# A change to a kernel

A Trainium2 kernel in raw Bass. Each change is traced through the code before it is run; then its result is given, and at the end why.

## The inputs

From the reference program:

~~~python
kernel_name = 'mk_seq_postln_d1_jaxref_r4_234f24'
~~~

The reference program's inputs, by name, type and shape:

~~~text
L0_attn_x: float32 [8, 512, 256]
L0_attn_Wq: float32 [256, 256]
L0_attn_Wk: float32 [256, 256]
L0_attn_Wv: float32 [256, 512]
L0_attn_Wg: float32 [256, 512]
L0_attn_Wo: float32 [512, 256]
L0_attn_gn_weight: float32 [128]
L0_ffn_w_gate: int32 [768, 256]
L0_ffn_w_up: int32 [768, 256]
L0_ffn_w_down: int32 [256, 768]
~~~

## The kernel

This version passes the check below. Parts that the changes do not touch are left out, as marked.

~~~python
from contextlib import ExitStack
import numpy as np
import concourse.bass as bass
from concourse import mybir
F32 = mybir.dt.float32
F32R = mybir.dt.float32r
I32 = mybir.dt.int32
ALU = mybir.AluOpType
ACT = mybir.ActivationFunctionType
P = 128
D = 256
KD = D // P
H = 4
DK = 64
DV = 128
V = H * DV
HID = 768
HB = HID // P
SEQ = 512
TS = SEQ // P
EPS = 1e-5
ROPE_BASE = 10000.0
SCALE = float(np.float32(1.0 / 127.0))
X1T_LAG, DOWN_LAG = 3, 6
WARM_UP = 8
FFN_LAG = 4
NATURAL = 2 * TS
FFN_PARTS = 6
# ... lines 29 to 48 left out
def build_block(nc, xT, x, w_proj, w_o, gn, w_ffn, rope, rope_by_row, out):
    tokens = x.shape[0]
    NT = tokens // P
    NSEQ = NT // TS
    LAST = NT + DOWN_LAG + 2
    FIRST_LOOP = 3
    with ExitStack() as ctx:
        def sb(name, shape, dt=F32):
            return ctx.enter_context(nc.sbuf_tensor(name, shape, dt))
        def bank(name):
            return ctx.enter_context(nc.psum_tensor(name, [P, 512], F32))
        def sem(name):
            return ctx.enter_context(nc.semaphore(name))
        NF = KD * 2 * HID + HB * D
        NFP = FFN_PARTS
        LINE = 16
# ... lines 65 to 69 left out
        v_sb = sb("v_sb", [P, 2, V])
# ... lines 71 to 105 left out
        eps = sb("eps", [P, H])
        half_neg = sb("half_neg", [P, H])
# ... lines 108 to 119 left out
        mv2 = sb("mv2", [P, 2, 2])
        ve2 = sb("ve2", [P, 2, 1])
        rs2 = sb("rs2", [P, 2, 1])
        wp_raw = wf_int[:, 0:3 * KD * 512].bitcast(F32).rearrange("p (c k n) -> p c k n", c=3, k=KD)
        z2 = wo_raw[:, 0:2, :]
        act_g, h_full, x2, x1_late = (
            wf_int[:, c * 512:(c + n) * 512].bitcast(F32).rearrange("p (r n) -> p r n", r=rings)
            for c, n, rings in ((0, 1, 2), (1, 1, 2), (2, 1, 2), (3, 2, 4)))
        def ffn_part(c):
            return slice(c * NF // NFP, (c + 1) * NF // NFP)
        def ffn_kept(c):
            shift = 3 * LINE if c * NF // NFP >= KD * 2 * HID else 0
            return slice(c * NF // NFP + shift, (c + 1) * NF // NFP + shift)
        def gate_up(w, k, kind, hb):
            at = (k * 2 + kind) * HID + hb * P
            return w[:, at:at + P]
        def down_w(w, hb):
            at = KD * 2 * HID + 3 * LINE + hb * D
            return w[:, at:at + D]
# ... lines 139 to 164 left out
        o_done, state_done = sem("o_done"), sem("state_done")
        state_half, state_kept = sem("state_half"), sem("state_kept")
        squared, ms_ready, rms_ready, y_ready = sem("squared"), sem("ms_ready"), sem("rms_ready"), sem("y_ready")
        yT_done, yT_high, yT_split = sem("yT_done"), sem("yT_high"), sem("yT_split")
        wo_done, z1_ready, z1_stats, z1_moments = sem("wo_done"), sem("z1_ready"), sem("z1_stats"), sem("z1_moments")
        z1_var, z1_rstd, x1_ready = sem("z1_var"), sem("z1_rstd"), sem("x1_ready")
        x1T_done, x1T_high, x1T_split = sem("x1T_done"), sem("x1T_high"), sem("x1T_split")
        x1_kept = sem("x1_kept")
        ffn_done = [sem(f"ffn_done{j}") for j in range(3)]
        silu_done = [sem(f"silu_done{j}") for j in range(3)]
        h_ready = [sem(f"h_ready{j}") for j in range(3)]
        h_high = [sem(f"h_high{j}") for j in range(3)]
        h_split = [sem(f"h_split{j}") for j in range(3)]
        down_done, z2_ready, z2_stats, z2_moments = sem("down_done"), sem("z2_ready"), sem("z2_stats"), sem("z2_moments")
        z2_var, z2_rstd, x2_ready = sem("z2_var"), sem("z2_rstd"), sem("x2_ready")
        stored = [sem(f"stored{r}") for r in range(2)]
        def half(h):
            return slice((h % 2) * DK, (h % 2 + 1) * DK)
        def head_bank(n, a):
            return b_ffn[a] if is_slot(n, 1) else b_head[a]
        def update_bank(s, t, j):
            return b_state[:, 0:2 * DV] if j == 0 else x1_bank(s, t)[:, 256:256 + 2 * DV]
        def scores_of(n, h):
            return head_bank(n, h % 2)[:, (h // 2) * P:(h // 2 + 1) * P]
        def o_of(n, h):
            return head_bank(n, h % 2)[:, 256 + (h // 2) * DV:256 + (h // 2 + 1) * DV]
        def exists(n, lo=0):
            return not isinstance(n, int) or lo <= n < NT
        def is_slot(s, n):
            return isinstance(s, int) and s == n
        def ffn_slot(s):
            return not isinstance(s, int) or FFN_LAG <= s < NT + FFN_LAG
        def states_to(q, t):
            return 3 * q + min(t + 1, TS - 1)
        def halves_to(n, q, t):
            return states_to(q, t) - (0 if is_slot(n, 0) else 1)
        def row_bank(t, k):
            return b_rows[(5 * t + k) % 2]
        def without_down(s):
            return isinstance(s, int) and s <= DOWN_LAG
        def natural(s):
            return isinstance(s, int) and s < NATURAL
        def q_block(t):
            return ((t + 1) // 2 % 2, 0) if t % 2 else (t // 2, 1)
        def gate_first(s, t):
            return not natural(s) and t != 1
        def has_q(s, t):
            return t % 2 == 0 or exists(s + 1)
        def qk_bank(s, t):
            return row_bank(t, 0 if natural(s) else 2)
        def v_bank(s, t):
            if not natural(s):
                return row_bank(t, 0)
            return b_ffn[1] if is_slot(s, 0) else row_bank(t, 1 if without_down(s) else 2)
        def g_bank(s, t):
            return b_ffn[0] if is_slot(s, 0) else row_bank(t, 3)
        def wo_bank(s, t):
            return b_rows[1] if is_slot(s, NT) else b_rows[0] if is_slot(s, NT + 1) else row_bank(t, 4)
        def down_bank(s, t):
            if isinstance(s, int) and s >= NT - 1:
                return b_rows[(1, 0, 1, 0, 1, 0, 1)[s - NT + 1]]
            return row_bank(t + 1, 1)
        def x1_bank(s, t):
            return b_state if isinstance(s, int) and s >= NT else b_ffn[(3 * t) % 2]
        def walk_and_drain(eng, slot, drain):
            for s in range(FIRST_LOOP * TS):
                slot(s, s // TS, s % TS, s + 2 < NT)
            with eng.Fori(FIRST_LOOP, NSEQ - 1) as q:
                for t in range(TS):
                    slot(TS * q + t, q, t, True)
            for s in range(NT - TS, NT):
                slot(s, s // TS, s % TS, s + 2 < NT)
            drain()
        def back(q, t, lag):
            d = t - lag
            return q + d // TS, d % TS
        block = ctx.enter_context(nc.Block())
        @block.sync
        def _(sp):
            def load_xT(pair, ring):
                sp.dma_start(xT_raw[:, ring], xT[bass.ds(pair * P, P), :].rearrange("p (k n) -> p k n", k=KD)).then_inc(xT_in[ring], 16)
            def load_x(pair, ring):
                rows = x[bass.ds(pair * 2 * P, 2 * P), :].rearrange("(a p) d -> p a d", p=P)
                sp.dma_start(x_sb[:, 2 * ring:2 * ring + 2, :], rows).then_inc(x_in[ring], 16)
            def load_w_proj(c):
                for k in range(KD):
                    sp.dma_start(wp_raw[:, c, k], w_proj[c, k]).then_inc(wp_in[KD * c + k], 16)
            load_xT(0, 0)
            load_w_proj(0)
            load_w_proj(1)
            load_w_proj(2)
            sp.dma_start(rope_sb[:, 0], rope[0]).then_inc(rope_in[0], 16)
            sp.dma_start(rope_sb[:, 1], rope[1]).then_inc(rope_in[1], 16)
            load_xT(1, 1)
            sp.dma_start(wo_raw[:], w_o).then_inc(wo_in, 16)
            sp.dma_start(gn_sb[:], gn).then_inc(gn_in, 16)
            load_x(0, 0)
            sp.wait_ge(wp_split, 3 * KD)
            for c in range(NFP):
                if c == 1:
                    sp.wait_ge(xT_split, 2)
                    load_xT(2, 0)
                if c == 2:
                    sp.dma_start(rope_sb[:, 2], rope[2]).then_inc(rope_in[2], 16)
                sp.dma_start(wf_int[:, ffn_part(c)], w_ffn[c]).then_inc(wf_in[c], 16)
            sp.dma_start(rope_sb[:, 3], rope[3]).then_inc(rope_in[3], 16)
            load_x(1, 1)
            for r in range(2):
                sp.dma_start(rope_q[:, r], rope_by_row[r]).then_inc(rope_q_in[r], 16)
            def slot(s, q, t):
                ring = t // 2
                pair = 2 * q + t // 2 + 2
                if natural(s) and t % 2 == 1 and not is_slot(s, 1):
                    sp.wait_ge(xT_split, s + 1)
                    load_xT(pair, ring)
                if not natural(s) and t % 2 == 0 and (not isinstance(s, int) or 2 * pair < NT):
                    sp.wait_ge(xT_split, s + 2)
                    load_xT(pair, ring)
                m = s - 3
                if t % 2 == 0 and exists(m) and (not isinstance(s, int) or m + 4 < NT):
                    qm, tm = back(q, t, 3)
                    sp.wait_ge(z1_ready, m + 1)
                    load_x(2 * qm + tm // 2 + 2, tm // 2)
                n = s - DOWN_LAG - 2
                if exists(n):
                    tn = back(q, t, DOWN_LAG + 2)[1]
                    sp.wait_ge(x2_ready, n + 1)
                    sp.dma_start(out[bass.ds(n * P, P), :], x2[:, tn % 2, :]).then_inc(stored[tn % 2], 16)
            def drain():
                for s in range(NT, LAST):
                    slot(s, s // TS, s % TS)
                for r in range(2):
                    sp.wait_ge(stored[r], 16 * (NT // 2))
            walk_and_drain(sp, lambda s, q, t, ahead: slot(s, q, t), drain)
        @block.tensor
        def _(pe):
            def wait_bank(s, k, stages):
                n, banks = len(stages), 2 if len(stages) == len(row_stages) else 1
                for d in range(banks, 6 * n, banks):
                    back_slots, stage = divmod(k - d, n)
                    lag, read = stages[stage]
                    m = s + back_slots - lag
                    if exists(m):
                        pe.wait_ge(read, m + 1)
                        return
            row_stages = [(0, v_copied), (DOWN_LAG + 1, z2_ready), (0, rot_parts), (0, g_gated), (2, z1_ready)]
            first_row_stages = [row_stages[2], row_stages[1], row_stages[0], *row_stages[3:]]
            turn_stages = [(2, yT_split), (0, qkT_kept)]
            def split_product(dst, stat, mov, begun=False, more=False, last_waits=None):
                n = len(stat)
                for i in range(n):
# ... lines 316 to 338 left out
            def turn_qk(s, q, t):
                if exists(s):
                    pe.wait_ge(rotated, s + 1)
                    wait_bank(s, 1, turn_stages)
                    for b in range(0 if natural(s) else 2, 4):
                        mm = pe.transpose(b_turn[:, b * P:(b + 1) * P], qk[:, t % 2, b * P:(b + 1) * P], ident[:])
                    mm.then_inc(qkT_done, 1)
            def project(s, q, t, c, done):
# ... lines 347 to 389 left out
                mm.then_inc(done, 1)
            def query_block(dst, pair, block, last_waits=None):
                stat = [(wp_hi[:, 0, k, block * P:(block + 1) * P], wp_lo[:, 0, k, block * P:(block + 1) * P])
                        for k in range(KD)]
                mov = [(xT_hi[:, pair, k, :], xT_lo[:, pair, k, :]) for k in range(KD)]
                return split_product(dst[:, 0:256], stat, mov, last_waits=last_waits)
            def keys_and_queries(s, q, t, last_waits=None):
                if not exists(s):
                    return
# ... lines 399 to 404 left out
                only_k = not has_q(s, t)
                mm = split_product(dst[:, 256:512], stat, mov, last_waits=last_waits if only_k else None)
                if has_q(s, t):
                    mm = query_block(dst, *q_block(t), None if is_slot(s, NATURAL) else last_waits)
                mm.then_inc(qk_done, 1)
                if is_slot(s, NATURAL):
# ... lines 411 to 435 left out
                def q_of(n, tn, h):
                    if natural(n):
                        return qkT[half(h), h // 2]
                    return qT[half(h), tn // 2, h // 2, (tn % 2) * P:(tn % 2 + 1) * P]
# ... lines 440 to 454 left out
            def turn_x1(s, q, t):
                n, tn = s - X1T_LAG, back(q, t, X1T_LAG)[1]
                if exists(n):
                    pe.wait_ge(x1_ready, n + 1)
                    if isinstance(s, int) and s >= NT:
                        pe.wait_ge(state_kept, 3 * NSEQ)
                        pe.wait_ge(x1T_split, n)
                    elif ffn_slot(s - 1):
# ... lines 463 to 469 left out
            def retain(s, q, t):
                n, (qn, tn) = s - 1, back(q, t, 1)
                if not exists(n):
                    return
                pe.wait_ge(masked, n + 1)
                pe.wait_ge(v_copied, n + 1)
                for h in range(H):
                    mm = pe.matmul(o_of(n, h), attn[:, h, :], v_sb[:, tn % 2, h * DV:(h + 1) * DV],
                                   start=False, stop=True, skip_group_check=True)
                mm.then_inc(o_done, 1)
            def update_state(s, q, t):
                n, tn = s - 1, back(q, t, 1)[1]
# ... lines 482 to 497 left out
            def turn_y(s, q, t):
                n = s - 2
                if exists(n):
                    pe.wait_ge(y_ready, n + 1)
                    wait_bank(s, 0, turn_stages)
                    if is_slot(s, NATURAL):
                        pe.wait_ge(q_first_copied, 1)
                    for h in range(H):
                        mm = pe.transpose(b_turn[:, h * P:(h + 1) * P], y[:, h * P:(h + 1) * P], ident[:])
                    mm.then_inc(yT_done, 1)
            def gate_up_block(s, q, t, j, wide, last_waits=None):
                if not ffn_slot(s):
                    return
                f, ring = s - FFN_LAG, ((t - FFN_LAG) // 2) % 2
                hb, dst = 3 * (t % 2) + j, b_ffn[(3 * t + j) % 2]
                if j == 0:
                    pe.wait_ge(x1T_split, s - 3 if isinstance(s, int) and s >= NT and t % 2 else s - 2)
                if j == 0 and not (isinstance(s, int) and s >= NT) and t > 0:
                    pe.wait_ge(state_half, halves_to(s - 1, q, t - 1))
# ... lines 517 to 560 left out
            def sum_wide():
                pe.wait_ge(low_squared, NFP)
                pe.wait_ge(x1T_split, 1)
                pe.matmul(b_ffn[1][:, 0:NFP], ones[:], wide_rows[:], start=True, stop=True).then_inc(wide_summed, 1)
            def warm(n):
                for _ in range(n):
                    pe.matmul(b_state[:, 0:P], ones[:], ones[:], start=True, stop=True)
            def first_projection(s, q, t):
                if natural(s):
                    project(s, q, t, 0, qk_done)
                else:
                    project(s, q, t, 1, v_done)
# ... lines 573 to 591 left out
            def to_outputs(s, q, t):
                if isinstance(s, int) and s <= FFN_LAG:
                    retain(s, q, t)
                    attention_out(s, q, t)
                else:
                    attention_out(s, q, t)
                    retain(s, q, t)
                if not is_slot(s, 0):
                    turn_qk(s, q, t)
            def slot(s, q, t, wide):
                if is_slot(s, FFN_LAG + 1):
                    gate_up_block(s - 1, q, t - 1, 0, wide)
                else:
                    first_projection(s, q, t)
                to_projections(s, q, t, wide)
                if not is_slot(s, NT - 1):
                    gate_up_block(s, q, t, 0, wide)
                    to_outputs(s, q, t)
            def drain(wide):
                last = (NT - 1, NSEQ - 1, TS - 1)
                at = lambda t: (NT + t, NSEQ, t)
                retain(*last)
                attention_out(*last)
                gate_up_block(*last, 0, wide)
                down(*last, wide, (0,), free=(z1_ready, NT - 2))
                turn_qk(*last)
                down(*last, wide, (1,))
                gate_up_block(*last, 1, wide)
                down(*last, wide, (2,), last_waits=lambda: free_heads(*at(0)))
                recall_and_score(*at(0))
                turn_y(*at(0))
                gate_up_block(*last, 2, wide)
                turn_x1(*at(0))
                retain(*at(0))
                attention_out(*at(0))
                down(*at(0), wide, (0,), free=(g_gated, NT))
                gate_up_block(*at(0), 0, wide)
                down(*at(0), wide, (1,))
                gate_up_block(*at(0), 1, wide)
                down(*at(0), wide, (2,))
                turn_y(*at(1))
                down(*at(1), wide, (0,), free=(z1_ready, NT - 1))
                gate_up_block(*at(0), 2, wide)
                turn_x1(*at(1))
                attention_out(*at(1))
                gate_up_block(*at(1), 0, wide)
                down(*at(1), wide, (1,))
                gate_up_block(*at(1), 1, wide)
                gate_up_block(*at(1), 2, wide)
                turn_x1(*at(2))
                down(*at(1), wide, (2,))
                down(*at(2), wide, (0,), free=(z1_ready, NT))
                gate_up_block(*at(2), 0, wide)
                gate_up_block(*at(2), 1, wide)
                down(*at(2), wide, (1,))
                gate_up_block(*at(2), 2, wide)
                gate_up_block(*at(3), 0, wide)
                down(*at(2), wide, (2,))
                gate_up_block(*at(3), 1, wide)
                gate_up_block(*at(3), 2, wide)
                down(*at(3), wide, (0, 1, 2), free=(z2_ready, NT - 4))
                down(*at(4), wide, (0, 1, 2), free=(z2_ready, NT - 3))
                down(*at(5), wide, (0, 1, 2), free=(z2_ready, NT - 2))
            def rest(wide):
                for s in range(FFN_LAG + 1, FIRST_LOOP * TS):
                    slot(s, s // TS, s % TS, wide)
                with pe.Fori(FIRST_LOOP, NSEQ - 1) as q:
                    for t in range(TS):
                        slot(TS * q + t, q, t, wide)
                for s in range(NT - TS, NT):
                    slot(s, s // TS, s % TS, wide)
                drain(wide)
# ... lines 664 to 681 left out
        def _(act):
            def split_xT(s, q, t):
                ring, at = t // 2, (t % 2) * P
                act.wait_ge(xT_in[ring], 16 * (q + 1))
                if exists(s - 4):
                    act.wait_ge(g_done, s - 3)
                act.copy(xT_hi[:, ring, :, at:at + P], xT_raw[:, ring, :, at:at + P]).then_inc(xT_high, 1)
            def keep_qk(s, q, t):
                n = s - 1
                if exists(n):
                    act.wait_ge(qkT_done, n + 1)
                    if exists(n - 1):
                        act.wait_ge(scores_done, n)
                    first = 0 if natural(n) else 2
                    act.copy(qkT[:, first:4], b_turn[:, first * P:512].rearrange("p (b n) -> p b n", n=P)).then_inc(
                        qkT_kept, 1)
            def turn_quarters(dst, src, a):
                low, high = slice(a * DK, a * DK + DK // 2), slice(a * DK + DK // 2, (a + 1) * DK)
                act.copy(dst[low], src[high, 0:256])
                return act.copy(dst[high], src[low, 0:256])
            def turn_q(s, q, t, a):
                if exists(s) and has_q(s, t):
                    if a == 0:
                        act.wait_ge(q_cosines, s - NATURAL + 1)
                        if not is_slot(s, NATURAL):
                            act.wait_ge(q_parts, s - 7)
                    last = turn_quarters(q_turn, qk_bank(s, t), a)
                    if a == 1:
                        last.then_inc(rot_parts, 1)
            def copy_first_q():
                act.wait_ge(q_first_done, 1)
                act.copy(q_first[:], b_turn[:, 0:256]).then_inc(q_first_copied, 1)
            def turn_first_q():
                act.wait_ge(q_first_copied, 1)
                turn_quarters(q_first_turn, q_first, 0)
                turn_quarters(q_first_turn, q_first, 1).then_inc(q_first_turned, 1)
            def keep_x1(s, q, t):
                n, tn = s - 4, back(q, t, 4)[1]
                if exists(n):
                    act.wait_ge(x1_ready, n + 1)
                    if is_slot(s, FFN_LAG):
                        act.wait_ge(low_squared, NFP - 2)
                    if exists(n - 4):
                        act.wait_ge(z2_ready, n - 3)
                    act.copy(x1_late[:, tn, :], x1[:, tn, :]).then_inc(x1_kept, 1)
            def copy_v(s, q, t):
                if exists(s):
                    act.wait_ge(v_done, s + 1)
                    if exists(s - 2):
                        act.wait_ge(o_done, s - 1)
                        act.wait_ge(state_done, states_to(*back(q, t, 2)))
                    act.copy(v_sb[:, t % 2], v_bank(s, t)[:]).then_inc(v_copied, 1)
            def split_x1T(s, q, t):
                n = s - X1T_LAG
                if exists(n):
                    ring, at = ((t - 3) // 2) % 2, ((t - 3) % 2) * P
                    act.wait_ge(x1T_done, n + 1)
                    if exists(n - 4):
                        act.wait_ge(ffn_done[2], n - 2 if (t - 3) % 2 == 0 else n - 3)
                    act.copy(x1T_hi[:, ring, :, at:at + P],
                             x1_bank(s, t)[:, 0:KD * P].rearrange("p (k n) -> p k n", k=KD)).then_inc(x1T_high, 1)
            def gate_v(s, q, t):
                if exists(s):
                    act.wait_ge(g_done, s + 1)
                    if exists(s - 2):
                        act.wait_ge(y_ready, s - 1)
                    act.activation(g_sb[:, t % 2], g_bank(s, t)[:], ACT.Silu).then_inc(g_gated, 1)
            def split_y(s, q, t):
                n = s - 2
                if exists(n):
                    act.wait_ge(yT_done, n + 1)
                    if exists(n - 1):
                        act.wait_ge(wo_done, n)
                    act.copy(yT_hi[:], b_turn[:]).then_inc(yT_high, 1)
            def mean_squares(s, q, t):
                n, tn = s - 1, back(q, t, 1)[1]
                if exists(n):
                    act.wait_ge(o_done, n + 1)
                    if exists(n - 2):
                        act.wait_ge(ms_ready, n - 1)
# ... lines 762 to 766 left out
            def gate(s, t, j):
                if not ffn_slot(s):
                    return
                u, f = (3 * t + j) % 2, s - FFN_LAG
                act.wait_ge(ffn_done[j], f + 1)
                if j == 2:
                    act.wait_ge(h_ready[0], f + 1)
                elif exists(f - 1):
                    act.wait_ge(h_ready[j + 1], f)
                act.activation(act_g[:, u], b_ffn[u][:, 0:256], ACT.Silu, scale=SCALE).then_inc(silu_done[j], 1)
            def split_h(s, t, j):
                if not ffn_slot(s):
                    return
                hb, u, f = 3 * (t % 2) + j, (3 * t + j) % 2, s - FFN_LAG
                act.wait_ge(h_ready[j], f + 1)
                if exists(f - 4):
                    act.wait_ge(down_done, f - 2 if t % 2 == 0 else f - 3)
                act.copy(h_hi[:, ((t - FFN_LAG) // 2) % 2, hb], h_full[:, u]).then_inc(h_high[j], 1)
            def split_ffn(c):
                act.wait_ge(wf_in[c], 16)
                act.copy(wf_hi[:, ffn_kept(c)], wf_int[:, ffn_part(c)]).then_inc(wf_high, 1)
            def sum_low_ffn(c):
                act.wait_ge(wf_split, c + 1)
                act.activation(wf_int[:, ffn_part(c)].bitcast(F32), wf_lo[:, ffn_kept(c)].bitcast(F32), ACT.Square,
                               accum_out=wide_rows[:, c:c + 1]).then_inc(low_squared, 1)
            act.wait_ge(filled, 1)
            act.activation(silu_first[:], half_neg[:, 0:1], ACT.Silu)
            def split_w_proj(c, k):
                act.wait_ge(wp_in[KD * c + k], 16)
                act.copy(wp_hi[:, c, k], wp_raw[:, c, k]).then_inc(wp_high, 1)
# ... lines 797 to 878 left out
            def slot(s, q, t, ahead):
                prev = (s - 1, *back(q, t, 1))
                if not natural(s):
                    steady_slot(s, q, t)
                    return
                if s <= FFN_LAG:
                    early_slot(s, q, t)
                    return
                if s == FFN_LAG + 1:
                    first_ffn_slot(s, q, t)
                    return
                mean_squares(*prev)
                keep_qk(s, q, t)
                gate(s - 1, t - 1, 1)
                split_h(s - 1, t - 1, 0)
                keep_x1(s, q, t)
                split_h(s - 1, t - 1, 1)
                split_xT(s + 2, *back(q, t, -2))
                copy_v(s, q, t)
                gate(s - 1, t - 1, 2)
                split_x1T(s, q, t)
                split_y(s, q, t)
                split_h(s - 1, t - 1, 2)
                gate_v(s, q, t)
                gate(s, t, 0)
            def drain():
                last = (NT - 1, NSEQ - 1, TS - 1)
                at = lambda t: (NT + t, NSEQ, t)
                keep_x1(*at(0))
                gate_v(*last)
                mean_squares(*last)
                gate(NT - 1, TS - 1, 0)
                keep_qk(*at(0))
                split_h(NT - 1, TS - 1, 0)
                gate(NT - 1, TS - 1, 1)
                split_y(*at(0))
                split_h(NT - 1, TS - 1, 1)
                split_x1T(*at(0))
                gate(NT - 1, TS - 1, 2)
                mean_squares(*at(0))
                split_h(NT - 1, TS - 1, 2)
                gate(NT, 0, 0)
                gate(NT, 0, 1)
                split_y(*at(1))
                split_h(NT, 0, 0)
                split_x1T(*at(1))
                gate(NT, 0, 2)
                keep_x1(*at(1))
                split_h(NT, 0, 1)
                gate(NT + 1, 1, 0)
                split_h(NT, 0, 2)
                split_h(NT + 1, 1, 0)
                gate(NT + 1, 1, 1)
                split_x1T(*at(2))
                gate(NT + 1, 1, 2)
                split_h(NT + 1, 1, 1)
                split_h(NT + 1, 1, 2)
                gate(NT + 2, 2, 0)
                gate(NT + 2, 2, 1)
                split_h(NT + 2, 2, 0)
                split_h(NT + 2, 2, 1)
                gate(NT + 2, 2, 2)
                gate(NT + 3, 3, 0)
                split_h(NT + 2, 2, 2)
                keep_x1(*at(2))
                split_h(NT + 3, 3, 0)
                keep_x1(*at(3))
                gate(NT + 3, 3, 1)
                gate(NT + 3, 3, 2)
                split_h(NT + 3, 3, 1)
                split_h(NT + 3, 3, 2)
            walk_and_drain(act, slot, drain)
        @block.vector
        def _(dve):
            def split_w_proj(c, k):
                dve.wait_ge(wp_high, KD * c + k + 1)
                dve.tensor_tensor(wp_lo[:, c, k], wp_raw[:, c, k], wp_hi[:, c, k].bitcast(F32),
                                  ALU.subtract).then_inc(wp_split, 1)
            def halves(ap):
                return ap.rearrange("p (c e f) -> p c e f", e=2, f=DK // 2)
            def split_ffn(c):
                part, kept = ffn_part(c), ffn_kept(c)
                dve.wait_ge(wf_high, c + 1)
                dve.tensor_tensor(wf_lo[:, kept], wf_int[:, part], wf_hi[:, kept].bitcast(F32),
                                  ALU.subtract).then_inc(wf_split, 1)
            def split_wo():
                dve.wait_ge(wo_scaled, 1)
                dve.tensor_copy(wo_hi[:], wo_raw[:]).then_inc(wo_high, 1)
                dve.wait_ge(wo_high, 1)
                dve.tensor_tensor(wo_lo[:], wo_raw[:], wo_hi[:].bitcast(F32), ALU.subtract).then_inc(wo_split, 1)
            def tell_wide():
                dve.wait_ge(wide_summed, 1)
                dve.tensor_scalar(wide_rows[:], b_ffn[1][:, 0:NFP], 0.0, None, ALU.not_equal, ALU.add,
                                  accum_out=wide_parts[:]).then_inc(wide_known, 1)
                dve.wait_ge(wide_known, 1)
                dve.tensor_copy(wide_flag[:], wide_parts[:]).then_inc(wide_known, 1)
            def moments_2(n, tn, waited=False):
                if exists(n):
                    if not waited:
                        dve.wait_ge(z2_stats, n + 1)
                    dve.bn_aggr(mv2[:, tn % 2], st2[:, tn % 2]).then_inc(z2_moments, 1)
            def rotate_cos(s, q, t):
                if exists(s):
                    dve.wait_ge(qk_done, s + 1)
                    if isinstance(s, int) and s < TS:
                        dve.wait_ge(rope_in[s], 16)
                    if exists(s - 1):
                        dve.wait_ge(rotated, s)
                    both = rope_sb[:, t, 0].unsqueeze(2).broadcast_to((P, 2 * H, 2, DK // 2))
                    dve.tensor_tensor(halves(rot_c[:]), halves(qk_bank(s, t)[:]), both, ALU.mult)
            def rotate_sin(s, q, t):
                if exists(s):
                    src, sin = halves(qk_bank(s, t)[:]), rope_sb[:, t, 1]
                    for e in range(2):
                        last = dve.tensor_tensor(halves(rot_s[:])[:, :, e], src[:, :, 1 - e], sin, ALU.mult)
                    last.then_inc(rot_parts, 1)
            def rotate(s, q, t):
                if exists(s):
                    dve.wait_ge(rot_parts, s + 1)
                    if exists(s - DOWN_LAG - 1):
                        dve.wait_ge(z2_stats, s - DOWN_LAG)
                    if exists(s - 2):
                        dve.wait_ge(qkT_done, s - 1)
# ... lines 1002 to 1018 left out
            def rotate_q(s, q, t):
                if exists(s) and has_q(s, t):
                    pair, block = q_block(t)
                    if is_slot(s, NATURAL) or is_slot(s, NATURAL + 1):
                        dve.wait_ge(rope_q_in[pair], 16)
                    dve.wait_ge(z2_stats, s - DOWN_LAG)
                    dve.tensor_tensor(rot_c[:, 0:256], qk_bank(s, t)[:, 0:256], rope_q[:, pair, block, 0],
                                      ALU.mult).then_inc(q_cosines, 1)
            def sum_k(s, q, t):
                if exists(s):
# ... lines 1029 to 1039 left out
            def finish_q(s, q, t):
                if not natural(s) and has_q(s, t):
                    pair, block = q_block(t)
                    dve.wait_ge(rot_parts, s + 1)
                    dve.tensor_tensor(rot_s[:, 0:256], q_turn[:], rope_q[:, pair, block, 1], ALU.mult).then_inc(
                        q_parts, 1)
                    dve.wait_ge(q_parts, 1 if is_slot(s, NATURAL) else s - 6)
                    if not (isinstance(s, int) and s < NATURAL + 3):
                        dve.wait_ge(scores_done, s - 1 if t % 2 else s - 2)
                    dve.tensor_tensor(qT[:, pair, block], rot_c[:, 0:256], rot_s[:, 0:256], ALU.add).then_inc(
                        q_rotated, 1)
            def finish_first_q():
                dve.wait_ge(q_rotated, 1)
                dve.tensor_tensor(rot_c[:, 0:256], q_first[:], rope_q[:, 0, 0, 0], ALU.mult)
                dve.wait_ge(q_first_turned, 1)
                dve.tensor_tensor(rot_s[:, 0:256], q_first_turn[:], rope_q[:, 0, 0, 1], ALU.mult).then_inc(q_parts, 1)
                dve.wait_ge(q_parts, 2)
                dve.tensor_tensor(qT[:, 0, 0], rot_c[:, 0:256], rot_s[:, 0:256], ALU.add).then_inc(q_rotated, 1)
            def hidden(s, t, j):
                if not ffn_slot(s):
# ... lines 1060 to 1066 left out
                elif exists(f - 1):
                    dve.wait_ge(h_split[j + 1], f)
                dve.tensor_tensor(h_full[:, u], b_ffn[u][:, 256:512], act_g[:, u], ALU.mult).then_inc(h_ready[j], 1)
            def norm_1(s, q, t):
                n, tn = s - X1T_LAG, back(q, t, X1T_LAG)[1]
                if exists(n):
                    dve.wait_ge(z1_rstd, n + 1)
                    if exists(n - 4):
                        dve.wait_ge(x1_kept, n - 3)
                        dve.wait_ge(x1T_done, n - 3)
                    dve.tensor_scalar(x1[:, tn, :], z1[:], mv1[:, 0:1], rs1[:, 0:1], ALU.subtract,
                                      ALU.mult).then_inc(x1_ready, 1)
            def norm_2(s, q, t):
                n, (qn, tn) = s - DOWN_LAG - 1, back(q, t, DOWN_LAG + 1)
                r = tn % 2
                if exists(n):
                    dve.wait_ge(z2_rstd, n + 1)
                    if exists(n - 2):
                        dve.wait_ge(stored[r], 16 * (2 * qn + tn // 2))
                    dve.tensor_scalar(x2[:, r, :], z2[:, r, :], mv2[:, r, 0:1], rs2[:, r, 0:1], ALU.subtract,
                                      ALU.mult).then_inc(x2_ready, 1)
            def mask(s, q, t):
                n = s - 1
                if exists(n):
                    dve.wait_ge(scores_done, n + 1)
                    if is_slot(s, 1):
                        dve.wait_ge(consts, 1)
                    if exists(n - 1):
                        dve.wait_ge(o_done, n)
                    by_half = attn[:].rearrange("p (c a) n -> p a c n", a=2)
                    for a in range(2):
                        last = dve.tensor_tensor(by_half[:, a], head_bank(n, a)[:, 0:256].rearrange("p (c n) -> p c n", c=2),
                                                 causal[:].unsqueeze(1).broadcast_to((P, 2, P)), ALU.mult)
                    last.then_inc(masked, 1)
            def split_x1T(s, q, t):
                n = s - X1T_LAG
                if exists(n):
                    ring, at = ((t - 3) // 2) % 2, ((t - 3) % 2) * P
                    dve.wait_ge(x1T_high, n + 1)
                    dve.tensor_tensor(x1T_lo[:, ring, :, at:at + P],
                                      x1_bank(s, t)[:, 0:KD * P].rearrange("p (k n) -> p k n", k=KD),
                                      x1T_hi[:, ring, :, at:at + P].bitcast(F32), ALU.subtract).then_inc(x1T_split, 1)
            def split_y(s, q, t):
                n = s - 2
                if exists(n):
                    dve.wait_ge(yT_high, n + 1)
                    dve.tensor_tensor(yT_lo[:], b_turn[:], yT_hi[:].bitcast(F32), ALU.subtract).then_inc(yT_split, 1)
            def add_lower(s, q, t):
                n, (qn, tn) = s - 1, back(q, t, 1)
                if exists(n) and not is_slot(n, 1) and tn < TS - 1:
                    flat = state[:].rearrange("p c n -> p (c n)")
                    dve.wait_ge(state_done, states_to(qn, tn))
                    if tn == 0:
                        dve.tensor_copy(flat, update_bank(s, t, 1)).then_inc(state_half, 1)
                    else:
                        dve.tensor_tensor(flat, update_bank(s, t, 1), flat, ALU.add).then_inc(state_half, 1)
            def add_upper(s, q, t):
                n, (qn, tn) = s - 1, back(q, t, 1)
                if exists(n) and tn < TS - 1:
                    flat = state[:].rearrange("p c n -> p (c n)")
                    if is_slot(n, 1):
                        dve.wait_ge(state_done, states_to(qn, tn))
                    else:
                        dve.wait_ge(state_half, halves_to(n, qn, tn))
                    dve.tensor_tensor(flat, update_bank(s, t, 0), flat, ALU.add).then_inc(state_kept, 1)
            def gated_output(s, q, t):
                n, tn = s - 1, back(q, t, 1)[1]
# ... lines 1134 to 1143 left out
            def residual_1(s, q, t):
                n, (qn, tn) = s - 2, back(q, t, 2)
                if exists(n):
                    dve.wait_ge(wo_done, n + 1)
                    dve.wait_ge(x_in[tn // 2], 16 * (qn + 1))
                    if exists(n - 1):
                        dve.wait_ge(x1_ready, n)
                    dve.tensor_tensor(z1[:], wo_bank(s, t)[:, 0:D], x_sb[:, tn, :], ALU.add).then_inc(z1_ready, 1)
                    dve.wait_ge(z1_ready, n + 1)
                    dve.bn_stats(st1[:], z1[:]).then_inc(z1_stats, 1)
            def moments_1(n, waited=False):
                if exists(n):
                    if not waited:
                        dve.wait_ge(z1_stats, n + 1)
                    dve.bn_aggr(mv1[:], st1[:]).then_inc(z1_moments, 1)
            def residual_2(s, q, t):
                n, tn = s - DOWN_LAG, back(q, t, DOWN_LAG)[1]
                if exists(n):
                    dve.wait_ge(down_done, n + 1)
                    dve.wait_ge(x1_kept, n + 1)
                    if exists(n - 2):
                        dve.wait_ge(x2_ready, n - 1)
                    dve.scalar_tensor_tensor(z2[:, tn % 2], down_bank(s, t)[:, 0:D], SCALE * SCALE, x1_late[:, tn, :],
                                             ALU.mult, ALU.add).then_inc(z2_ready, 1)
            def stats_2(s, q, t):
                n, tn = s - DOWN_LAG, back(q, t, DOWN_LAG)[1]
                if exists(n):
                    dve.wait_ge(z2_ready, n + 1)
                    dve.bn_stats(st2[:, tn % 2], z2[:, tn % 2]).then_inc(z2_stats, 1)
            dve.wait_ge(xT_high, 1)
            dve.tensor_tensor(xT_lo[:, 0, :, 0:P], xT_raw[:, 0, :, 0:P], xT_hi[:, 0, :, 0:P].bitcast(F32),
                              ALU.subtract).then_inc(xT_first, 1)
            for c in range(3):
                for k in range(KD):
                    split_w_proj(c, k)
            def steady_slot(s, q, t):
                prev = (s - 1, *back(q, t, 1))
                norm_2(*prev)
                if is_slot(s, NATURAL + 1):
                    finish_first_q()
                norm_1(s, q, t)
                if not is_slot(s, NATURAL + 1):
                    finish_q(*prev)
                gated_output(*prev)
                hidden(s - 1, t - 1, 1)
# ... lines 1189 to 1193 left out
                rotate_q(s, q, t)
                moments_2(s - DOWN_LAG - 1, back(q, t, DOWN_LAG + 1)[1], waited=has_q(s, t))
                if not gate_first(s, t):
                    hidden(s - 1, t - 1, 2)
# ... lines 1198 to 1261 left out
            def slot(s, q, t):
                prev = (s - 1, *back(q, t, 1))
                if not natural(s):
                    steady_slot(s, q, t)
                    return
                if s <= FFN_LAG:
                    early_slot(s, q, t)
                    return
                if s == FFN_LAG + 1:
                    first_ffn_slot(s, q, t)
                    return
                norm_2(*prev)
                norm_1(s, q, t)
                rotate_cos(s, q, t)
                rotate_sin(s, q, t)
                gated_output(*prev)
                hidden(s - 1, t - 1, 1)
                residual_2(*prev)
                stats_2(*prev)
                rotate(s, q, t)
                moments_2(s - DOWN_LAG - 1, back(q, t, DOWN_LAG + 1)[1], waited=True)
                hidden(s - 1, t - 1, 2)
                mask(s, q, t)
                split_x1T(s, q, t)
                add_lower(s, q, t)
                split_y(s, q, t)
                add_upper(s, q, t)
                residual_1(s, q, t)
                hidden(s, t, 0)
                moments_1(s - 2, waited=True)
            def drain():
# ... lines 1293 to 1338 left out
                stats_2(*at(2))
                moments_2(NT - 4, 0)
                hidden(NT + 3, 3, 1)
                hidden(NT + 3, 3, 2)
                residual_2(*at(3))
                norm_2(*at(3))
                stats_2(*at(3))
                moments_2(NT - 3, 1)
                residual_2(*at(4))
                stats_2(*at(4))
                norm_2(*at(4))
                moments_2(NT - 2, 2)
                residual_2(*at(5))
                stats_2(*at(5))
                moments_2(NT - 1, 3)
                norm_2(*at(5))
                norm_2(*at(6))
            walk_and_drain(dve, lambda s, q, t, ahead: slot(s, q, t), drain)
        @block.gpsimd
        def _(pool):
            pool.memset(ones[:], 1.0).then_inc(ones_filled, 1)
            pool.memset(eps[:], EPS)
            pool.memset(ident[:], 0.0)
            pool.memset(causal[:], 1.0)
            pool.memset(half_neg[:], -0.5).then_inc(filled, 1)
            pool.wait_ge(filled, 1)
            pool.affine_select(out=ident[:], in_=ident[:], compare_op=ALU.not_equal, fill=1.0, base=0,
                               pattern=[[-1, P]], channel_multiplier=1)
            pool.affine_select(out=causal[:], in_=causal[:], compare_op=ALU.is_ge, fill=0.0, base=0,
                               pattern=[[1, P]], channel_multiplier=-1).then_inc(consts, 1)
            def split_xT(s, q, t):
                ring, at = t // 2, (t % 2) * P
                if is_slot(s, 1):
                    pool.wait_ge(xT_first, 1)
                pool.wait_ge(xT_high, s + 1)
                pool.tensor_tensor(xT_lo[:, ring, :, at:at + P], xT_raw[:, ring, :, at:at + P],
                                   xT_hi[:, ring, :, at:at + P].bitcast(F32), ALU.subtract).then_inc(
                                       xT_split, 2 if is_slot(s, 1) else 1)
            def split_h(s, t, j):
                if not ffn_slot(s):
                    return
                u, hb = (3 * t + j) % 2, 3 * (t % 2) + j
                ring = ((t - FFN_LAG) // 2) % 2
                pool.wait_ge(h_high[j], s - FFN_LAG + 1)
                pool.tensor_tensor(h_lo[:, ring, hb], h_full[:, u], h_hi[:, ring, hb].bitcast(F32),
                                   ALU.subtract).then_inc(h_split[j], 1)
            def rms_norm(s, q, t):
                n, tn = s - 1, back(q, t, 1)[1]
                if exists(n):
                    pool.wait_ge(squared, 4 * n + 4)
                    if exists(n - 2):
                        pool.wait_ge(y_ready, n - 1)
                    pool.tensor_tensor(ms_eps[:, tn % 2], ms[:, tn % 2], eps[:], ALU.add).then_inc(ms_ready, 1)
                    pool.wait_ge(ms_ready, n + 1)
                    pool.tensor_tensor(rms[:, tn % 2], ms_eps[:, tn % 2], half_neg[:], ALU.pow).then_inc(rms_ready, 1)
            def inv_std(n, moments, var, rstd, mv, ve, rs):
                if exists(n):
                    pool.wait_ge(moments, n + 1)
                    pool.tensor_tensor(ve, mv[:, 1:2], eps[:, 0:1], ALU.add).then_inc(var, 1)
                    pool.wait_ge(var, n + 1)
                    pool.tensor_tensor(rs, ve, half_neg[:, 0:1], ALU.pow).then_inc(rstd, 1)
            def inv_std_1(s, q, t):
                inv_std(s - 2, z1_moments, z1_var, z1_rstd, mv1[:], ve1[:], rs1[:])
            def inv_std_2(s, q, t):
                r = back(q, t, DOWN_LAG + 1)[1] % 2
                inv_std(s - DOWN_LAG - 1, z2_moments, z2_var, z2_rstd, mv2[:, r], ve2[:, r], rs2[:, r])
            def scale_wo():
                pool.wait_ge(wo_in, 16)
                pool.wait_ge(gn_in, 16)
                flat = wo_raw[:].rearrange("p h n -> p (h n)")
                pool.tensor_tensor(flat, flat, gn_sb[:, 0:1].broadcast_to((P, H * D)), ALU.mult).then_inc(wo_scaled, 1)
            split_xT(1, 0, 1)
            def steady_slot(s, q, t):
                prev = (s - 1, *back(q, t, 1))
                inv_std_1(*prev)
                rms_norm(*prev)
                split_h(s - 1, t - 1, 0)
                split_h(s - 1, t - 1, 1)
                if is_slot(s, NATURAL):
                    split_xT(s + 2, *back(q, t, -2))
                if exists(s + 3):
                    split_xT(s + 3, *back(q, t, -3))
                inv_std_2(s, q, t)
                split_h(s - 1, t - 1, 2)
            def slot(s, q, t, ahead):
                if not natural(s):
                    steady_slot(s, q, t)
                    return
                before = (s - 1, *back(q, t, 1))
                if s <= FFN_LAG + 1:
                    rms_norm(*before)
                    inv_std_1(*before)
                else:
                    inv_std_1(*before)
                    rms_norm(*before)
                split_h(s - 1, t - 1, 0)
                split_h(s - 1, t - 1, 1)
                if ahead:
                    split_xT(s + 2, *back(q, t, -2))
                if is_slot(s, 0):
                    scale_wo()
                inv_std_2(s, q, t)
                split_h(s - 1, t - 1, 2)
            def drain():
                last = (NT - 1, NSEQ - 1, TS - 1)
                at = lambda t: (NT + t, NSEQ, t)
                rms_norm(*last)
                inv_std_1(*last)
                split_h(NT - 1, TS - 1, 0)
                split_h(NT - 1, TS - 1, 1)
                rms_norm(*at(0))
                split_h(NT - 1, TS - 1, 2)
                inv_std_1(*at(0))
                inv_std_2(*at(0))
                split_h(NT, 0, 0)
                split_h(NT, 0, 1)
                inv_std_1(*at(1))
                split_h(NT, 0, 2)
                split_h(NT + 1, 1, 0)
                inv_std_2(*at(1))
                split_h(NT + 1, 1, 1)
                split_h(NT + 1, 1, 2)
                inv_std_2(*at(2))
                split_h(NT + 2, 2, 0)
                split_h(NT + 2, 2, 1)
                split_h(NT + 2, 2, 2)
                split_h(NT + 3, 3, 0)
                inv_std_2(*at(3))
                split_h(NT + 3, 3, 1)
                split_h(NT + 3, 3, 2)
                inv_std_2(*at(4))
                inv_std_2(*at(5))
                inv_std_2(*at(6))
            walk_and_drain(pool, slot, drain)
def kernel(L0_attn_x, L0_attn_Wq, L0_attn_Wk, L0_attn_Wv, L0_attn_Wg, L0_attn_Wo, L0_attn_gn_weight,
           L0_ffn_w_gate, L0_ffn_w_up, L0_ffn_w_down):
    import concourse.bacc as bacc
    from concourse.bass_utils import run_bass_kernel_spmd
    def laid(a):
        return np.ascontiguousarray(np.asarray(a))
    x = laid(L0_attn_x).reshape(-1, D)
    rows = lambda w: w.reshape(-1, P, w.shape[1]).transpose(1, 0, 2)
    proj = np.concatenate([np.asarray(w) for w in (L0_attn_Wq, L0_attn_Wk, L0_attn_Wv, L0_attn_Wg)], 1)
    gate_up = np.concatenate([np.asarray(L0_ffn_w_gate).T, np.asarray(L0_ffn_w_up).T], 1)
    ffn = np.concatenate([rows(gate_up).reshape(P, KD * 2 * HID),
                          rows(np.asarray(L0_ffn_w_down).T).reshape(P, HB * D)], 1)
    rope, rope_by_row = rope_tables()
    arrays = {
        "in_xT": laid(x.reshape(-1, 2 * P, KD, P).transpose(0, 3, 2, 1)).reshape(-1, KD * 2 * P),
        "in_x": x,
        "in_w_proj": laid(proj.reshape(KD, P, 3, 512).transpose(2, 0, 1, 3)),
        "in_w_o": laid(rows(np.asarray(L0_attn_Wo))),
        "in_gn": laid(L0_attn_gn_weight).reshape(P, 1),
        "in_w_ffn": laid(ffn.reshape(P, FFN_PARTS, -1).swapaxes(0, 1)),
        "in_rope": rope,
        "in_rope_by_row": rope_by_row,
    }
    nc = bacc.Bacc("TRN2", target_bir_lowering=False, num_devices=1)
    args = [nc.dram_tensor(n, a.shape, mybir.dt.from_np(a.dtype), kind="ExternalInput").ap()
            for n, a in arrays.items()]
    out = nc.dram_tensor("out_0", x.shape, F32, kind="ExternalOutput").ap()
    build_block(nc, *args, out)
    result = run_bass_kernel_spmd(nc, [arrays], core_ids=[0])
    return result.results[0]["out_0"].reshape(np.asarray(L0_attn_x).shape)
~~~

## The check

Each version is built for the chip and then run in the instruction-level simulator with its race detector on. The run must end, and the outputs must be finite and agree with the reference within bounds. A version can fail by a data race, a semaphore race, a deadlock, NaN or inf, wrong values, a read of memory that it has not written, or a refusal by the build. The simulator fills memory that was never written with NaN and refuses most reads of bytes that still belong to an earlier tile. The race detector takes semaphore waits and drains, with what follows from them, as order. Queue order serves between TensorE's matmuls and transposes, except in the row-tile case below; on another engine it does not order a compute instruction's write after an earlier compute instruction's read, whatever the distance. It also counts as data races, when nothing orders them, two engines on one PSUM bank and 32-partition quadrant, reads included; two matmuls from different row tiles of one tiling mode into one bank and quadrant; and two Pool instructions in which different Q7 cores both read or both write the same 16 partitions, the cores being counted from each operand's start partition. A wait on an engine's compute instruction covers its earlier compute instructions. Most reads of SBUF or PSUM bytes last written under another tensor's name are refused, padding included.

## Change 1, to the kernel above

~~~diff
--- before.py
+++ after.py
@@ -177,6 +177,8 @@
         h_split = [sem(f"h_split{j}") for j in range(3)]
         down_done, z2_ready, z2_stats, z2_moments = sem("down_done"), sem("z2_ready"), sem("z2_stats"), sem("z2_moments")
         z2_var, z2_rstd, x2_ready = sem("z2_var"), sem("z2_rstd"), sem("x2_ready")
+        last_centred, last_half, last_stored = sem("last_centred"), sem("last_half"), sem("last_stored")
+        last_var, last_rstd = sem("last_var"), sem("last_rstd")
         stored = [sem(f"stored{r}") for r in range(2)]
         def half(h):
             return slice((h % 2) * DK, (h % 2 + 1) * DK)
@@ -200,6 +202,8 @@
             return states_to(q, t) - (0 if is_slot(n, 0) else 1)
         def row_bank(t, k):
             return b_rows[(5 * t + k) % 2]
+        def x2_of(n, r):
+            return v_sb[:, r, 0:D] if isinstance(n, int) and n >= NT - 2 else x2[:, r, :]
         def without_down(s):
             return isinstance(s, int) and s <= DOWN_LAG
         def natural(s):
@@ -289,12 +293,16 @@
                 if exists(n):
                     tn = back(q, t, DOWN_LAG + 2)[1]
                     sp.wait_ge(x2_ready, n + 1)
-                    sp.dma_start(out[bass.ds(n * P, P), :], x2[:, tn % 2, :]).then_inc(stored[tn % 2], 16)
+                    if is_slot(n, NT - 1):
+                        sp.dma_start(out[n * P:(n + 1) * P, 0:P], x2_of(n, tn % 2)[:, 0:P]).then_inc(stored[tn % 2], 16)
+                    else:
+                        sp.dma_start(out[bass.ds(n * P, P), :], x2_of(n, tn % 2)).then_inc(stored[tn % 2], 16)
             def drain():
                 for s in range(NT, LAST):
                     slot(s, s // TS, s % TS)
                 for r in range(2):
                     sp.wait_ge(stored[r], 16 * (NT // 2))
+                sp.wait_ge(last_stored, 16)
             walk_and_drain(sp, lambda s, q, t, ahead: slot(s, q, t), drain)
         @block.tensor
         def _(pe):
@@ -947,6 +955,13 @@
                 gate(NT + 3, 3, 2)
                 split_h(NT + 3, 3, 1)
                 split_h(NT + 3, 3, 2)
+                r = (NT - 1) % 2
+                act.wait_ge(last_centred, 1)
+                act.wait_ge(last_rstd, 1)
+                act.wait_ge(o_done, NT)
+                act.activation(x2_of(NT - 1, r)[:, P:D], z2[:, r, P:D], ACT.Copy, scale=rs2[:, r, 0:1]).then_inc(last_half, 1)
+                act.wait_ge(last_half, 1)
+                act.dma_start(out[(NT - 1) * P:NT * P, P:D], x2_of(NT - 1, r)[:, P:D]).then_inc(last_stored, 16)
             walk_and_drain(act, slot, drain)
         @block.vector
         def _(dve):
@@ -1081,9 +1096,11 @@
                 r = tn % 2
                 if exists(n):
                     dve.wait_ge(z2_rstd, n + 1)
-                    if exists(n - 2):
+                    if is_slot(n, NT - 2):
+                        dve.wait_ge(o_done, NT)
+                    elif exists(n - 2):
                         dve.wait_ge(stored[r], 16 * (2 * qn + tn // 2))
-                    dve.tensor_scalar(x2[:, r, :], z2[:, r, :], mv2[:, r, 0:1], rs2[:, r, 0:1], ALU.subtract,
+                    dve.tensor_scalar(x2_of(n, r), z2[:, r, :], mv2[:, r, 0:1], rs2[:, r, 0:1], ALU.subtract,
                                       ALU.mult).then_inc(x2_ready, 1)
             def mask(s, q, t):
                 n = s - 1
@@ -1170,6 +1187,15 @@
                 if exists(n):
                     dve.wait_ge(z2_ready, n + 1)
                     dve.bn_stats(st2[:, tn % 2], z2[:, tn % 2]).then_inc(z2_stats, 1)
+            def finish_last():
+                r = (NT - 1) % 2
+                dve.wait_ge(z2_moments, NT)
+                dve.tensor_tensor(ve2[:, r], mv2[:, r, 1:2], eps[:, 0:1], ALU.add).then_inc(last_var, 1)
+                dve.tensor_scalar(z2[:, r], z2[:, r], mv2[:, r, 0:1], None, ALU.subtract).then_inc(last_centred, 1)
+                norm_2(NT + 5, NSEQ, 5)
+                dve.wait_ge(last_centred, 1)
+                dve.wait_ge(last_rstd, 1)
+                dve.tensor_scalar(x2_of(NT - 1, r)[:, 0:P], z2[:, r, 0:P], rs2[:, r, 0:1], None, ALU.mult).then_inc(x2_ready, 1)
             dve.wait_ge(xT_high, 1)
             dve.tensor_tensor(xT_lo[:, 0, :, 0:P], xT_raw[:, 0, :, 0:P], xT_hi[:, 0, :, 0:P].bitcast(F32),
                               ALU.subtract).then_inc(xT_first, 1)
@@ -1351,8 +1377,7 @@
                 residual_2(*at(5))
                 stats_2(*at(5))
                 moments_2(NT - 1, 3)
-                norm_2(*at(5))
-                norm_2(*at(6))
+                finish_last()
             walk_and_drain(dve, lambda s, q, t, ahead: slot(s, q, t), drain)
         @block.gpsimd
         def _(pool):
@@ -1468,7 +1493,8 @@
                 split_h(NT + 3, 3, 2)
                 inv_std_2(*at(4))
                 inv_std_2(*at(5))
-                inv_std_2(*at(6))
+                pool.wait_ge(last_var, 1)
+                pool.tensor_tensor(rs2[:, (NT - 1) % 2], ve2[:, (NT - 1) % 2], half_neg[:, 0:1], ALU.pow).then_inc(last_rstd, 1)
             walk_and_drain(pool, slot, drain)
 def kernel(L0_attn_x, L0_attn_Wq, L0_attn_Wk, L0_attn_Wv, L0_attn_Wg, L0_attn_Wo, L0_attn_gn_weight,
            L0_ffn_w_gate, L0_ffn_w_up, L0_ffn_w_down):
~~~

### Trace

1. The diff, hunk by hunk.
 - H1: adds five semaphores: `last_centred`, `last_half`, `last_stored`, `last_var`, `last_rstd`.
 - H2: `x2_of(n, r)` gives `v_sb[:, r, 0:D]` for integer n >= NT-2, else `x2[:, r, :]`.
 - H3: SP stores row block NT-1 only in columns 0:128. Others go through `x2_of`. The drain also waits `last_stored` 16.
 - H4: ACT's drain ends with a scaled Copy of `z2[:, r, P:D]` into `v_sb` and its own store.
 - H5: `norm_2` for NT-2 waits `o_done` NT instead of `stored[r]`, and writes `x2_of`.
 - H6: `finish_last` on DVE: variance plus eps, centring in place, `norm_2` of NT-2, scaling of columns 0:128.
 - H7: `norm_2(*at(5))` and `norm_2(*at(6))` give way to `finish_last()`.
 - H8: Pool's `inv_std_2(*at(6))` gives way to a wait on `last_var` and one pow into `rs2`.

2. Indices. NT = 4·NSEQ. `r = (NT - 1) % 2` is 1. `norm_2(NT + 5, NSEQ, 5)`: n = NT+5-7 = NT-2; back(q, 5, 7) has d = -2, so tn = 2 and r = 0. Pool's `inv_std_2(*at(5))` has the same n and r = 0. SP's last slots are s = NT+6 and NT+7: n = NT-2 (tn 2, ring 0) and NT-1 (tn 3, ring 1). Inside the Fori n is not an int, so `x2_of` gives x2; the unrolled slots up to s = NT-1 reach n = NT-9 at SP and NT-8 in `norm_2`. Only the drain uses v_sb.

3. Shapes. `v_sb` is [P, 2, 512] F32; `[:, r, 0:D]` is [P, 256], `[:, 0:P]` and `[:, P:D]` are its halves. `z2[:, r, P:D]` is [P, 128]. `ve2[:, r]`, `mv2[:, r, 1:2]`, `rs2[:, r, 0:1]`, `eps[:, 0:1]` are [P, 1]. They agree.

4. Is v_sb free when overwritten? Its readers are `retain` and presumably `update_state`. `retain(*at(0))` has n = NT-1 and brings `o_done` to NT. It waits `v_copied` NT, so all of ACT's `copy_v` writes are finished. `update_state` is partly left out, but the printed drain has no call to it, and `turn_x1(*at(0))` waits `state_kept` 3·NSEQ before `retain(*at(0))` is issued; all updates thus precede it. The Trainium skill's TensorE page says matmuls complete in program order, so `o_done` NT covers the earlier reads. DVE waits it in `norm_2` before both its v_sb writes; ACT waits it itself.

5. `finish_last`, first instruction. `z2_moments` NT comes from `moments_2(NT - 1, 3)`, into `mv2[:, 1]`. The write of `ve2[:, 1]` follows an earlier Pool read for NT-3. DVE's `norm_2(*at(4))` waited `z2_rstd` NT-2, which that pow incremented; closed. Pool may meanwhile write `ve2[:, 0]` for NT-2, other bytes. `eps` comes from a Pool memset; DVE waited `consts` in slot 1, a later Pool instruction, so it is visible.

6. In-place centring of `z2[:, 1]`. Writer: `residual_2(*at(5))`; its `z2_ready` is waited in `stats_2`. Reader: bn_stats; `moments_2(NT - 1, 3)` is called without waited=True, so it waits `z2_stats` NT before this write. `norm_2` of NT-3, reading ring 1, was covered by `residual_2(*at(5))` waiting `x2_ready` NT-2. Does in-place break under a two-port mode? Input and output are the same pattern, not a shifted overlap, so each element is read before its own write. The mean scalar is covered by `z2_moments`. z2 aliases wo_raw, whose use ended with `wo_split` at the start; no printed late reader.

7. `norm_2` of NT-2: waits `z2_rstd` NT-1, delivered by Pool's `inv_std_2(*at(5))`, which needs `z2_moments` NT-1, met. It reads z2 and mv2 ring 0, no longer written. The lost `stored[0]` wait protected x2[:, 0]; this write is in v_sb, so nothing is left exposed. It brings `x2_ready` to NT-1.

8. Pool's last pow. It waits `last_var` 1. The earlier reader of `rs2[:, 1]` is `norm_2` of NT-3 on DVE, issued before the `last_var` instruction; a wait on an engine's compute instruction covers its earlier compute instructions. `ve2[:, 1]` was written by that instruction. `half_neg` is Pool's own, waited through `filled`. One increment of `last_rstd`. `z2_rstd` ends at NT-1; does anybody wait NT? Only `norm_2` of NT-1 did, and that call is gone.

9. DVE's final scaling waits `last_centred` and `last_rstd`, reads z2 ring 1 columns 0:128, writes v_sb ring 1 columns 0:128, `x2_ready` to NT. ACT reads columns 128:256 of z2 and writes 128:256 of v_sb: disjoint from DVE. Both only read rs2.

10. ACT's Copy. Scale is a [P, 1] SBUF operand; the skill's ScalarE page lets scale be a per-partition pointer. Bias is left at its default. Copy is a cheap function present in every set. Could the builder refuse Copy with a pointer scale? The page speaks of Copy operand handling without details; nothing there prohibits it, though this point rests on the general statement. Result is (z2 - mean)·rstd, as before.

11. The DMAs. ACT waits `last_half` 1 before its store. SP waits `x2_ready` NT, then reads columns 0:128 only, which ACT does not write. Destinations in `out` are the same rows, columns 0:128 and 128:256: no common byte. SP and ACT are both HWDGE issuers, and runs are 512 B.

12. `stored` counts. Each ring still gets NT/2 stores of 16. The store of NT-2 may now be in flight with that of NT-4 on `stored[0]`, likewise NT-1 with NT-3. Could a wait be met by mixed increments? Ring 0's last intermediate wait is `norm_2` of NT-4, passed before its own x2_ready, so before either store was issued. Ring 1 is the same with NT-3. The only remaining waits are SP's 16·(NT/2), which need every increment. `last_stored` has one source and is waited at 16.

13. Progress. DVE needs Pool (`z2_rstd` NT-1, then `last_rstd`). Pool needs `last_var`, which DVE issues before `norm_2`. ACT needs DVE, Pool and PE, none of which waits for ACT afterwards. SP needs `x2_ready` NT and `last_stored`. No cycle. `o_done` NT is reached by PE long before DVE's end.

14. Semaphores. Printed ones number about 46, the rest lie in left-out lines; five more is small growth.

15. Weighing. No fault follows from the printed lines. The riskiest new access is the overwrite of v_sb while TensorE may read it, closed by `dve.wait_ge(o_done, NT)` and `act.wait_ge(o_done, NT)`. The residual doubts are the pointer scale on Copy and left-out users of v_sb. The version is expected to pass.

Verdict before the run: it passes the check (chance of passing: 88 in 100).

### Result

The version passed the check.

## Why change 1 passed

A near version failed with a semaphore race:

~~~text
SemaphoreRace: DVE (I-8429) increments semaphore 199:z2_var from 31 to 32 and is not ordered after Pool (I-8914)'s wait for it >= 31, which can be met by Pool (I-8912) (incremented it to 31) and also by this update: on hardware the wait may pass after either.
~~~

From that version to this one (the hunks that bear on the fault; 4 others are left out):

~~~diff
--- before.py
+++ after.py
@@ -179,4 +179,5 @@
         z2_var, z2_rstd, x2_ready = sem("z2_var"), sem("z2_rstd"), sem("x2_ready")
         last_centred, last_half, last_stored = sem("last_centred"), sem("last_half"), sem("last_stored")
+        last_var, last_rstd = sem("last_var"), sem("last_rstd")
         stored = [sem(f"stored{r}") for r in range(2)]
         def half(h):
@@ -1186,11 +1191,10 @@
                 r = (NT - 1) % 2
                 dve.wait_ge(z2_moments, NT)
-                dve.tensor_tensor(ve2[:, r], mv2[:, r, 1:2], eps[:, 0:1], ALU.add).then_inc(z2_var, 1)
+                dve.tensor_tensor(ve2[:, r], mv2[:, r, 1:2], eps[:, 0:1], ALU.add).then_inc(last_var, 1)
                 dve.tensor_scalar(z2[:, r], z2[:, r], mv2[:, r, 0:1], None, ALU.subtract).then_inc(last_centred, 1)
-                norm_2(NT + DOWN_LAG, NSEQ + 1, 2)
+                norm_2(NT + 5, NSEQ, 5)
                 dve.wait_ge(last_centred, 1)
-                dve.wait_ge(z2_rstd, NT)
-                dve.wait_ge(stored[r], 16 * (NT // 2 - 1))
-                dve.tensor_scalar(x2[:, r, 0:P], z2[:, r, 0:P], rs2[:, r, 0:1], None, ALU.mult).then_inc(x2_ready, 1)
+                dve.wait_ge(last_rstd, 1)
+                dve.tensor_scalar(x2_of(NT - 1, r)[:, 0:P], z2[:, r, 0:P], rs2[:, r, 0:1], None, ALU.mult).then_inc(x2_ready, 1)
             dve.wait_ge(xT_high, 1)
             dve.tensor_tensor(xT_lo[:, 0, :, 0:P], xT_raw[:, 0, :, 0:P], xT_hi[:, 0, :, 0:P].bitcast(F32),
@@ -1413,9 +1417,8 @@
                     pool.wait_ge(ms_ready, n + 1)
                     pool.tensor_tensor(rms[:, tn % 2], ms_eps[:, tn % 2], half_neg[:], ALU.pow).then_inc(rms_ready, 1)
-            def inv_std(n, moments, var, rstd, mv, ve, rs, last=False):
-                if exists(n):
-                    if not last:
-                        pool.wait_ge(moments, n + 1)
-                        pool.tensor_tensor(ve, mv[:, 1:2], eps[:, 0:1], ALU.add).then_inc(var, 1)
+            def inv_std(n, moments, var, rstd, mv, ve, rs):
+                if exists(n):
+                    pool.wait_ge(moments, n + 1)
+                    pool.tensor_tensor(ve, mv[:, 1:2], eps[:, 0:1], ALU.add).then_inc(var, 1)
                     pool.wait_ge(var, n + 1)
                     pool.tensor_tensor(rs, ve, half_neg[:, 0:1], ALU.pow).then_inc(rstd, 1)
@@ -1424,6 +1427,5 @@
             def inv_std_2(s, q, t):
                 r = back(q, t, DOWN_LAG + 1)[1] % 2
-                inv_std(s - DOWN_LAG - 1, z2_moments, z2_var, z2_rstd, mv2[:, r], ve2[:, r], rs2[:, r],
-                        is_slot(s, NT + DOWN_LAG))
+                inv_std(s - DOWN_LAG - 1, z2_moments, z2_var, z2_rstd, mv2[:, r], ve2[:, r], rs2[:, r])
             def scale_wo():
                 pool.wait_ge(wo_in, 16)
@@ -1492,5 +1494,6 @@
                 inv_std_2(*at(4))
                 inv_std_2(*at(5))
-                inv_std_2(*at(6))
+                pool.wait_ge(last_var, 1)
+                pool.tensor_tensor(rs2[:, (NT - 1) % 2], ve2[:, (NT - 1) % 2], half_neg[:, 0:1], ALU.pow).then_inc(last_rstd, 1)
             walk_and_drain(pool, slot, drain)
 def kernel(L0_attn_x, L0_attn_Wq, L0_attn_Wk, L0_attn_Wv, L0_attn_Wg, L0_attn_Wo, L0_attn_gn_weight,
~~~

The easiest place to break is the hand-over of the last variance from DVE to Pool. Pool's `inv_std_2(*at(5))` handles n = NT-2: it increments `z2_var` to NT-1 and waits for NT-1 before its pow. The message's 31 and 32 fit NT = 32.

In the near version `finish_last` added block NT-1's variance with `.then_inc(z2_var, 1)` on DVE. That add waits only for `z2_moments` NT, which DVE itself produces, so nothing ordered it after Pool's wait for 31 or after Pool's increment to 31. The message names the pair: DVE I-8429 can meet Pool I-8914's wait in place of Pool I-8912. Pool could then raise `ve2[:, 0]` to its power before its own add had landed.

Here DVE increments `last_var`, which has one increment and one wait, `pool.wait_ge(last_var, 1)`. Every `z2_var` increment is again Pool's own, each followed by its wait, as in the kernel before the change. `last_rstd` likewise has one producer. The deciding rule, that a wait must not be satisfiable by an unordered different increment, comes from the message.

The moved output tile holds as well: `o_done` NT is waited on DVE and on ACT before `v_sb` is overwritten.

On a chip. No chip run of this version is shown, and a pass in the simulator leaves that open.

The trace in hindsight. The forecast was right. Steps 5 and 8 cover this hand-over: they order the accesses around `last_var`, and step 8 counts the one increment of `last_rstd`, while neither counts the producers of `last_var`; step 12 tested mixed increments, but only on `stored`. No step asked whether DVE's variance could satisfy a Pool wait on `z2_var`, the near version's fault.

Step 2 is false in "NT-8 in `norm_2`": the printed call is `norm_2(*prev)`, so slot NT-1 passes NT-2 and n = NT-2-7 = NT-9. The conclusion stands.

Step 4 rests partly on left-out `update_state` and `attention_out`, step 5 on the early slots that call `mask`. The pass settles for the checker step 10's doubt about Copy with a pointer scale and step 15's about unseen users of `v_sb`.

To carry over. When one instruction of a counted series moves to another engine, check whether its increment can satisfy an earlier wait on that semaphore when it is ordered neither after that wait nor after the increments that the wait counted; here a separate semaphore with one producer kept the counts unambiguous.
